# Residual projection with gated low-rank experts, then residual per-batch adapter product

A Trainium2 kernel in raw Bass, and a series of changes to it. Each change is traced through the code, then its result is given.

The kernel works on two spans of 1024 tokens: it forms the first layer from seven quarter-sized products per span, adds gated low-rank expert terms, and then multiplies each of the eight batch rows by its selected adapter weight. Each operand of the seven products, the expert terms and the second layer is split into a high part, made by the scalar engine, and a low part, made by the vector engine, and the tensor engine accumulates three matmuls per pair in the eight PSUM banks of `banks`. The sync engine loads raw rows, GpSimd adds the identity for the residual, and the scalar engine also copies sums out of PSUM and issues the keep, reload and store DMAs. Every ordering between engines is an explicit semaphore wait on a count. In the second layer output `o` uses bank `(o + 4) % 8`, the second half of the last output the next bank, and output buffer `o % OUTS`.

## The inputs

The reference program's inputs, by name, type and shape:

~~~text
x: float32 [8, 256, 1024]
itok_B_0_7: int32 [8]
itok_B_0_15: int32 [8]
L0_cond_W: float32 [1024, 1024]
L0_cond_Wr: float32 [8, 1024]
L0_cond_A: float32 [8, 16, 1024]
L0_cond_B: float32 [8, 1024, 16]
L1_cond_weight: float32 [16, 1024, 1024]
~~~

## The kernel

This version passes the check below. Parts that the changes do not touch are left out, as marked.

~~~python
import concourse.bass as bass
from concourse import mybir
from contextlib import ExitStack
def cond_resid_kernel(nc, x, lang_ids, adapter_ids, w0, wr, a, b, w1, out):
    F32 = mybir.dt.float32
    F32R = mybir.dt.float32r
    I32 = mybir.dt.int32
    U32 = mybir.dt.uint32
    ALU = mybir.AluOpType
    ACT = mybir.ActivationFunctionType
    NB, T, D = x.shape
    E, R, _ = a.shape
    NA = w1.shape[0]
    P = 128
    Q = 4
    S = P // Q
    DQ = D // Q
    M = D // P
    HM = M // 2
    HALF = 512
    XT = HALF // P
    TT = T // P
    SPANS = NB * T // (2 * HALF)
    ER = E * R
    FC = ER + E
    LANG_BIAS = 5.0
    SCALING = 2.0
    GATE_STEPS = 10
    WARM = 44
    FILL = 12
    assert ER == P and M == 8 and T == 2 * P and SPANS == 2 and HALF == HM * P
    ORDER = (1, 2, 6, 7, 5, 4, 3)
    AT = {i: j for j, i in enumerate(ORDER)}
    QUARTERS = ("11", "22", "21", "12")
    ADDED = ("11", "22", "12")
    def product_end(s, i, r=HM - 1):
        first = 16 * (7 * s + AT[i])
        return first + HM * (r + 1) if s == 0 and i in (1, 2) else first + 12 + r + 1
    def k_end(s, i, k):
        return 16 * (7 * s + AT[i]) + HM * (k + 1)
    def x_item(s, h, t):
        return ("x", s, h, t)
    GROUPS = 3
    NW1 = NB * M
    L1_OUTS = NB * 2 * TT
    OUTS = 4
    KEPT = 4
    RAW = 3
    RAW1 = 5
    EARLY = 9
    EARLY_TURNS = 8
    LOADS = ([("a",)] + [x_item(0, 0, t) for t in range(XT)] + [("w", m) for m in range(HM)] +
             [x_item(0, 1, t) for t in range(XT)] + [("w", m) for m in range(HM, M)] + [("b",)] +
             [x_item(1, h, t) for h in range(2) for t in range(XT)])
    N_LOADS = len(LOADS)
    SLOT = {item: k % RAW for k, item in enumerate(LOADS)}
    for n in range(NW1):
        SLOT["w1", n] = (N_LOADS + n) % RAW if n < EARLY else (n - EARLY + RAW) % RAW1
    ALL_LOADS = LOADS + [("w1", n) for n in range(NW1)]
    TURN_AT = {item: k for k, item in enumerate(ALL_LOADS)}
    FILLS, BEFORE = {}, {}
# ... lines 62 to 66 left out
    PIECES = [("xt", t) for t in range(XT)] + [("wt", r) for r in range(HM)]
# ... lines 68 to 74 left out
    PIECE_AT = {p: k for k, p in enumerate(PIECES)}
    RING = 8
    UNITS = []
# ... lines 78 to 83 left out
    UNIT_AT = {u: n for n, u in enumerate(UNITS)}
# ... lines 85 to 89 left out
    x1_kept = nc.dram_tensor("x1_kept", [NB, P, M, T], F32, kind="Internal").ap()
    ctx = ExitStack()
    with ctx:
        def sb(name, shape, dt=F32):
            return ctx.enter_context(nc.sbuf_tensor(name, shape, dt))
        def sem(name):
            return ctx.enter_context(nc.semaphore(name))
        OP = HM * HALF
        W_SHAPE, X_SHAPE, RING_SHAPE, B_SHAPE = [P, 10 * OP], [P, M, D], [P, RING, HALF], [P, 2, D]
        with nc.sbuf_tensor("weights_f32", W_SHAPE, F32) as weights_f, \
                nc.sbuf_tensor("turned_w_f32", X_SHAPE, F32) as turned_wf, \
                nc.sbuf_tensor("tokens_f32", X_SHAPE, F32) as tokens_f, \
                nc.sbuf_tensor("ring_f32", RING_SHAPE, F32) as ring_f, \
                nc.sbuf_tensor("lora_b_f32", B_SHAPE, F32) as lora_b_f, \
                nc.sbuf_tensor("lora_g_f32", B_SHAPE, F32) as lora_g_f:
# ... lines 105 to 123 left out
        GT = 2 * XT
# ... lines 125 to 133 left out
        banks = ctx.enter_context(nc.psum_tensor("banks", [P, 8, HALF], F32))
        PLACES = ("1h", "1l", "2h", "2l", "6l", "4h", "7h", "5h", "6h", "3h")
        def op_at(name):
            return PLACES.index(name) * OP
# ... lines 138 to 140 left out
        def quarter_w(i, r, of=turned_wf):
            return of[:, r + (HM if i in (4, 5) else 0), (HALF if i in (3, 4) else 0):][:, 0:HALF]
        def u_part(i, r, low):
            if low and i in (7, 5, 4, 3):
# ... lines 145 to 147 left out
        early_lo = weights[:, op_at("6h"):op_at("6h") + 2 * OP].rearrange("p (m f) -> p m f", m=M)
        b_turned = weights_f[:, op_at("3h"):op_at("3h") + D]
        bd_sum = weights_f[:, op_at("3h") + D:op_at("3h") + D + HALF]
        def s2_sum(r):
            return sums2[:, r]
        t2_early = weights_f[:, op_at("4h"):op_at("4h") + OP].rearrange("p (m f) -> p m f", m=HM)
        def quarter_x(h, m, of=tokens_f):
            return of[:, h * XT:(h + 1) * XT, m * P:(m + 1) * P]
        def half_x(h, t, last):
            return tokens_f[:, h * XT + t, last * HALF:(last + 1) * HALF]
        def own_place(i, k, of):
            h, m = {7: (1, k), 5: (0, k), 4: (0, HM + k), 3: (1, HM + k)}[i]
            return quarter_x(h, m, of)
        def unit(s, i, k, low, of=ring):
            return of[:, UNIT_AT[s, i, k, low] % RING].rearrange("p (t f) -> p t f", t=XT)
# ... lines 163 to 167 left out
            return unit(s, i, k, low)
        assert [UNIT_AT[0, 6, k, low] for k in range(HM) for low in range(2)] == list(range(RING))
        def t2_by_tile(t, low):
            return ring[:, low::2, t * P:(t + 1) * P]
        def sides(p):
            kind = p[0]
            if kind == "xt":
                t = p[1]
                cut = slice(t * P, (t + 1) * P)
                return (tokens_f[:, t].rearrange("p (m f) -> p m f", m=M), early_hi[:, :, cut], early_lo[:, :, cut])
            if kind == "wt":
                r = p[1]
                pairs = weights[:, 0:4 * OP].rearrange("p (i l r f) -> p i l r f", i=2, l=2, r=HM)
                return (turned_wf[:, r].rearrange("p (i f) -> p i f", i=2), pairs[:, :, 0, r], pairs[:, :, 1, r])
            if kind == "b":
                return b_turned, bT_hi, bT_lo
            if kind == "bd":
                return bd_sum, bd_hi[:], bd_lo[:]
            if kind == "u":
                _, i, r = p
                return s2_sum(r) if i == 6 else quarter_w(i, r), u_part(i, r, 0), u_part(i, r, 1)
            _, s, i, k = p
            if (s, i) == (0, 6):
                return t2_early[:, :, k * P:(k + 1) * P], t2_by_tile(k, 0), t2_by_tile(k, 1)
            if i in (1, 2):
                return quarter_x(0, (HM if i == 2 else 0) + k), unit(s, i, k, 0), unit(s, i, k, 1)
            src = unit(s, i, k, 1, ring_f) if i == 6 else own_place(i, k, tokens_f)
            return src, x_part(s, i, k, 0), x_part(s, i, k, 1)
        def main_bank(s, r):
            return banks[:, (4 * s + r) % 8, :]
        def side_bank(s, r):
            return banks[:, (4 * s + 4 + r) % 8, :]
        def feature_bank(s, h, t):
            return (0 if s else 4) + 2 * h + t // 2
        def features_of(s, h):
            at = feature_bank(s, h, 0)
            return banks[:, at:at + 2, 0:2 * FC]
        def gT_ps(s):
            at = 0 if s else 4
            return banks[:, at:at + 2, :]
# ... lines 208 to 263 left out
        l1_copied = sem("l1_copied")
        stored = [sem(f"stored{s}") for s in range(OUTS)]
        def quarter_at(s, quarter, r):
            return 16 * s + HM * QUARTERS.index(quarter) + r
        def added_at(s, quarter, r):
            return 12 * s + HM * ADDED.index(quarter) + r
        def featured_at(s, h, t):
            return GT * s + XT * h + t
        def w1_part(g, low):
            if g % GROUPS == 2:
                return turned_w[:, HM * low:HM * (low + 1)].rearrange("p s (m f) -> p (s m) f", m=2)
            at = 4 * OP * (g % GROUPS) + 2 * OP * low
            return weights[:, at:at + 2 * OP].rearrange("p (m f) -> p m f", m=M)
        def w1_dest(n, low):
            return w1_part(n // HM, low)[:, :, (n % HM) * P:(n % HM + 1) * P]
        W1_TURNS = 4
        TURN_SLOT = [n % 2 if n < EARLY_TURNS else (n - EARLY_TURNS + 2) % W1_TURNS for n in range(NW1)]
        TURN_BEFORE = [max((k for k in range(n) if TURN_SLOT[k] == TURN_SLOT[n]), default=None) for n in range(NW1)]
# ... lines 282 to 292 left out
            return lora_g_f[:] if row % 2 == 0 else sums2[:].rearrange("p (s a) f -> p s (a f)", s=2)
        def x1_stays(row, j):
            return row in (4, 5) and j == 1 or row in (6, 7) and j == 0
        def x1_source(row, j):
            if not x1_stays(row, j):
                return x1_landed(row)[:, j].rearrange("p (m t) -> p m t", t=T)
            home = stage if j else lora_b_f
            return home[:].rearrange("p a (b n t) -> p (a b) n t", b=2, t=T)[:, :, row % 2]
        def x1_half(row, low, j):
            return x1_place(row, low)[:, j].rearrange("p (m t) -> p m t", t=T)
        def x1_part(row, low):
            return x1_place(row, low).rearrange("p s (m f) -> p (s m) f", m=HM)
        def raw_tile(slot):
            return raw[:, slot] if slot < RAW else ring_f[:, 2 * (slot - RAW):2 * (slot - RAW) + 2]\
                .rearrange("p s f -> p (s f)")
        def result_parts(o):
            parts = 2 if o == L1_OUTS - 1 else 1
            return [slice(n * HALF // parts, (n + 1) * HALF // parts) for n in range(parts)]
        def l1_bank(o):
            return banks[:, (o + 4) % 8, :]
        block = ctx.enter_context(nc.Block())
        @block.sync
        def _(sp):
            def fill(item, rows):
                s = SLOT[item]
                for c in range(Q):
                    sp.dma_start(raw_tile(s)[c * S:(c + 1) * S, :].rearrange("p (q j) -> p q j", q=Q),
                                 rows[:, :, c * DQ:(c + 1) * DQ]).then_inc(raw_loaded[s], 16)
            def load(item):
                if BEFORE[item]:
                    sp.wait_ge(transposed, TURN_AT[BEFORE[item]] + 1)
                if item[0] == "b":
                    for c in range(Q):
                        sp.dma_start(raw_tile(SLOT[item])[c * S:(c + 1) * S, :].rearrange("p (e f) -> p e f", e=E // Q),
                                     b_pairs[c]).then_inc(raw_loaded[SLOT[item]], 16)
                elif item[0] == "a":
                    fill(item, a_rows[:, :].rearrange("(q s) d -> s q d", s=S))
                elif item[0] == "x":
                    t0 = item[1] * 2 * HALF + item[2] * HALF + item[3] * P
                    fill(item, x_rows[t0:t0 + P, :].rearrange("(q s) d -> s q d", s=S))
                else:
                    fill(item, w0.rearrange("(q m s) d -> m s q d", m=M, s=S)[item[1]])
            def load_w1(n):
                item = ("w1", n)
                if BEFORE[item]:
                    sp.wait_ge(transposed, TURN_AT[BEFORE[item]] + 1)
                else:
                    sp.wait_ge(steps, product_end(1, 3))
                fill(item, w1_rows[bass.ds(ids[n // M] * D, D), :].rearrange("(q m s) d -> m s q d", m=M, s=S)[n % M])
            for item in LOADS:
                load(item)
            sp.wait_ge(adapters_loaded, 16)
            ids = [sp.value_load(adapters[0:1, r:r + 1], min_val=0, max_val=NA - 1) for r in range(NB)]
            for n in range(NW1):
                load_w1(n)
        @block.gpsimd
        def _(pool):
            nc.gpsimd.memset(wr_raw, 0.0).then_inc(wr_zeroed, 1)
            nc.gpsimd.memset(ident[:], 0.0).then_inc(consts, 1)
            nc.gpsimd.iota(iota_i[:], [[1, E]], base=0, channel_multiplier=0).then_inc(consts, 1)
            pool.wait_ge(consts, 1)
            nc.gpsimd.affine_select(out=ident[:], in_=ident[:], compare_op=ALU.not_equal, fill=1.0, base=0,
                                    pattern=[[-1, P]], channel_multiplier=1).then_inc(consts, 1)
            pool.wait_ge(consts, 3)
            def add_ones(item):
                m = item[1] % M
                spot = raw_tile(SLOT[item]).rearrange("p (q j) -> p q j", q=Q)[:, :, m * S:(m + 1) * S]
                pool.wait_ge(raw_loaded[SLOT[item]], FILLS[item] * (Q * 16))
                nc.gpsimd.tensor_tensor(spot, spot, ident[:].rearrange("p (q j) -> p q j", q=Q), ALU.add)\
                    .then_inc(ones_added, 1)
            def make_t1(t):
                pool.wait_ge(transposed, TURN_AT[x_item(0, 1, t)] + 1)
                pool.wait_ge(featured, featured_at(0, 0, t) + 1)
                if t == 0:
                    pool.wait_ge(lo_done, PIECE_AT["wt", HM - 1] + 1)
                else:
                    pool.wait_ge(t2_done, t)
                nc.gpsimd.tensor_tensor(half_x(0, t, 0), half_x(1, t, 0), half_x(0, t, 0), ALU.subtract)\
                    .then_inc(t1_done, 1)
            for m in range(HM):
                add_ones(("w", m))
            make_t1(0)
            make_t1(1)
            make_t1(2)
            add_ones(("w", HM))
            make_t1(3)
            for r in range(1, HM):
                add_ones(("w", HM + r))
            def make_s1(r):
                pool.wait_ge(gate_steps, GATE_STEPS)
                a21, a22 = quarter_w(5, r), quarter_w(4, r)
                nc.gpsimd.tensor_tensor(a21, a21, a22, ALU.add).then_inc(s1_done, 1)
            for r in range(HM):
                make_s1(r)
            for n in range(NW1):
                add_ones(("w1", n))
        @block.vector
        def _(dve):
# ... lines 391 to 412 left out
            def low(p):
# ... lines 414 to 420 left out
                _, high_part, low_part = sides(p)
                nc.vector.tensor_tensor(low_part, sides(p)[0], high_part.bitcast(F32), ALU.subtract).then_inc(lo_done, 1)
            def lows(kind, *which):
                for r in range(HM):
# ... lines 425 to 431 left out
            def make_t2(s, k):
# ... lines 433 to 436 left out
                else:
                    dve.wait_ge(t1_done, 2 * XT)
                    dve.wait_ge(steps, k_end(*UNITS[UNIT_AT[1, 6, k, 1] - RING][0:3]))
                    dst, b22, t1 = unit(1, 6, k, 1, ring_f), quarter_x(1, HM + k), quarter_x(0, k)
                nc.vector.tensor_tensor(dst, b22, t1, ALU.subtract).then_inc(t2_done, 1)
            def make_t3(s, t):
                dve.wait_ge(featured, featured_at(s, 1, t) + 1)
# ... lines 444 to 446 left out
            def make_t4(s, k):
# ... lines 448 to 451 left out
                else:
                    b21, t2 = quarter_x(0, HM + k), unit(1, 6, k, 1, ring_f)
                nc.vector.tensor_tensor(b21, b21, t2, ALU.subtract).then_inc(t4_done, 1)
            def sum_bd():
                nc.vector.tensor_tensor(bd_sum, b_turned[:, 0:HALF], b_turned[:, HALF:D], ALU.subtract)\
                    .then_inc(bd_summed, 1)
            def make_s4(r):
                dve.wait_ge(s2_done, r + 1)
                a12 = quarter_w(3, r)
                nc.vector.tensor_tensor(a12, a12, s2_sum(r), ALU.subtract).then_inc(s4_done, 1)
            def make_s3(r):
                dve.wait_ge(transposed, TURN_AT["w", HM + r] + 1)
                dve.wait_ge(lo_done, PIECE_AT["wt", r] + 1)
                a11, a21 = quarter_w(7, r), quarter_w(5, r)
                nc.vector.tensor_tensor(a11, a11, a21, ALU.subtract).then_inc(s3_done, 1)
            def make_s2(r):
                dve.wait_ge(s3_done, r + 1)
                nc.vector.tensor_tensor(s2_sum(r), quarter_w(4, r), quarter_w(7, r), ALU.subtract).then_inc(s2_done, 1)
            def make_gates(s):
                at = lambda step: s * GATE_STEPS + step
# ... lines 472 to 482 left out
                dve.wait_ge(gate_steps, at(2))
                nc.vector.tensor_tensor(drop[:], top[:, :, 1], largest[:], ALU.subtract).then_inc(drop_ready, 1)
                for j in range(GT):
                    last_index = nc.vector.max_index(top_i[:, j, :], top[:, j, :], logits[:, j, :])
# ... lines 487 to 498 left out
                nc.vector.scalar_tensor_tensor(out=gate2[:], in0=second[:], scalar=SCALING, in1=share[:],
                                               op0=ALU.mult, op1=ALU.mult).then_inc(gate_steps, 1)
                dve.wait_ge(gate_steps, at(7))
                for hot, gate in ((hot1, gate1), (hot2, gate2)):
                    last_hot = nc.vector.tensor_tensor(hot, hot, gate[:].unsqueeze(2).to_broadcast([P, GT, E]),
                                                       ALU.mult)
                last_hot.then_inc(gate_steps, 1)
                dve.wait_ge(gate_steps, at(8))
                nc.vector.tensor_tensor(gates, hot1, hot2, ALU.add).then_inc(gate_steps, 1)
                dve.wait_ge(gate_steps, at(9))
                h = h_all[:, :, 0:ER].rearrange("p j (e r) -> p j e r", e=E)
                nc.vector.tensor_tensor(h, h, gates.unsqueeze(3).to_broadcast([P, GT, E, R]), ALU.mult)\
                    .then_inc(gate_steps, 1)
            def gT_low(s):
                dve.wait_ge(gT_hi_done, s + 1)
                nc.vector.tensor_tensor(gT_lo, gT_ps(s), gT_hi.bitcast(F32), ALU.subtract).then_inc(gT_done, 1)
            def add_p1(s, r):
                dve.wait_ge(steps, product_end(s, 2, r))
                dve.wait_ge(p1_copied, HM * s + r + 1)
                nc.vector.tensor_tensor(sums13[:, r], side_bank(s, r), sums13[:, r], ALU.add).then_inc(p1_added, 1)
            def add_up(s, quarter, r):
                dve.wait_ge(lora_done, quarter_at(s, quarter, r) + 1)
                if quarter == "11":
                    dve.wait_ge(p1_added, HM * s + r + 1)
                elif quarter == "22":
                    dve.wait_ge(u3_copied, HM * s + r + 1)
                else:
                    dve.wait_ge(u2_copied, HM * s + r + 1)
                e = quarter_at(s, quarter, r)
                if KEPT <= e < quarter_at(1, "12", 0):
                    dve.wait_ge(kept[e % KEPT], e // KEPT * 16)
                part = (sums2 if quarter == "12" else sums13)[:, r]
                nc.vector.tensor_tensor(kept_slot(e), side_bank(s, r), part, ALU.add).then_inc(summed_up, 1)
            def x1_low(row):
                for j in range(2):
                    dve.wait_ge(x1_hi_done, 2 * row + j + 1)
                    nc.vector.tensor_tensor(x1_half(row, 1, j), x1_source(row, j), x1_half(row, 0, j).bitcast(F32),
                                            ALU.subtract).then_inc(x1_ready, 1)
            def turn_w1(n):
                item = ("w1", n)
# ... lines 539 to 546 left out
            def low_w1(n):
                dve.wait_ge(w1_hi_done, n + 1)
                nc.vector.tensor_tensor(w1_dest(n, 1), w1_turn(n).rearrange("p (m f) -> p m f", m=M),
                                        w1_dest(n, 0).bitcast(F32), ALU.subtract).then_inc(w1_ready, 1)
            turn(("a",))
            turn(x_item(0, 0, 0))
# ... lines 553 to 622 left out
            def span(s):
                if s == 0:
                    lows("u", 5)
                low(("x", s, 5, 0))
                for r in range(HM):
                    add_up(s, "11", r)
                low(("x", s, 5, 1))
                low(("x", s, 5, 2))
                low(("x", s, 5, 3))
                if s:
                    turn_w1(0)
                    turn_w1(1)
                    low_w1(0)
                    turn_w1(2)
                    low_w1(1)
                    turn_w1(3)
                else:
                    sum_bd()
                    for t in range(XT):
                        make_t4(0, t)
                    low(("bd",))
                    lows("u", 4)
                lows("x", s, 4)
                if s:
                    low_w1(2)
                    turn_w1(4)
                    low_w1(3)
                    turn_w1(5)
                for r in range(HM):
                    add_up(s, "22", r)
                if s == 0:
                    lows("u", 3)
                lows("x", s, 3)
                if s == 0:
                    for t in range(XT):
                        turn(x_item(1, 0, t))
                else:
                    low_w1(4)
                    turn_w1(6)
                    low_w1(5)
                    turn_w1(7)
                    low_w1(6)
                    low_w1(7)
# ... lines 666 to 706 left out
        def _(act):
# ... lines 708 to 712 left out
            def high(p):
                kind = p[0]
                if kind == "xt":
                    act.wait_ge(transposed, TURN_AT[x_item(0, 0, p[1])] + 1)
                elif kind == "wt":
                    act.wait_ge(transposed, TURN_AT["w", p[1]] + 1)
                elif kind == "b":
                    act.wait_ge(transposed, TURN_AT["b",] + 1)
                elif kind == "bd":
                    act.wait_ge(bd_summed, 1)
                elif kind == "u":
                    _, i, r = p
                    if i == 6:
                        act.wait_ge(s2_done, r + 1)
                        act.wait_ge(steps, product_end(0, 1))
                    elif i == 7:
                        act.wait_ge(s3_done, r + 1)
                        act.wait_ge(steps, product_end(0, 1))
                    elif i == 5:
                        act.wait_ge(s1_done, r + 1)
                        act.wait_ge(steps, product_end(0, 2))
                    elif i == 4:
                        act.wait_ge(transposed, TURN_AT["w", HM + r] + 1)
                        act.wait_ge(t4_done, XT)
                    else:
                        act.wait_ge(s4_done, r + 1)
                        act.wait_ge(lo_done, PIECE_AT["bd",] + 1)
                else:
                    _, s, i, k = p
                    if i == 6:
                        act.wait_ge(t2_done, HM * s + k + 1)
                    elif i == 7:
                        act.wait_ge(t3_done, (s + 1) * XT)
                    elif i == 5:
                        act.wait_ge(t1_done, (s + 1) * XT)
                    elif i == 4:
                        act.wait_ge(t4_done, s * HM + (HM if s == 0 else k + 1))
                    else:
                        act.wait_ge(transposed, TURN_AT[x_item(s, 1 if i == 3 else 0, XT - 1)] + 1)
                    if UNIT_AT[s, i, k, 0] >= RING:
                        last = UNITS[UNIT_AT[s, i, k, 0] - RING]
                        act.wait_ge(steps, k_end(*last[0:3]))
                    if i in (1, 2):
                        last = UNITS[UNIT_AT[s, i, k, 1] - RING]
                        act.wait_ge(steps, k_end(*last[0:3]))
                nc.scalar.activation(sides(p)[1], sides(p)[0], ACT.Copy).then_inc(hi_done, 1)
            def highs(kind, *which):
                for r in range(HM):
                    high((kind, *which, r))
            def copy_h(s, h):
# ... lines 763 to 766 left out
                nc.scalar.activation(h_all[:, h * XT:(h + 1) * XT, :].rearrange("p (k i) f -> p k (i f)", i=2),
                                     features_of(s, h), ACT.Copy).then_inc(h_copied, 1)
            def exponentials(s):
                act.wait_ge(drop_ready, s + 1)
                nc.scalar.activation(second[:], drop[:], ACT.Exp).then_inc(second_ready, 1)
            def gT_high(s):
                act.wait_ge(gT_turned, s + 1)
                if s:
                    act.wait_ge(lora_done, 16)
                nc.scalar.activation(gT_hi, gT_ps(s), ACT.Copy).then_inc(gT_hi_done, 1)
            def copy_p1(s, r):
                act.wait_ge(steps, product_end(s, 1, r))
                if s:
                    act.wait_ge(summed_up, added_at(0, "22", r) + 1)
                nc.scalar.activation(sums13[:, r], main_bank(s, r), ACT.Copy).then_inc(p1_copied, 1)
            def copy_u2(s, r):
                act.wait_ge(steps, product_end(s, 6, r))
                if s:
                    act.wait_ge(summed_up, added_at(0, "12", r) + 1)
                else:
                    act.wait_ge(s4_done, r + 1)
                    act.wait_ge(lo_done, PIECE_AT["u", 6, r] + 1)
                nc.scalar.activation(sums2[:, r], main_bank(s, r), ACT.Copy).then_inc(u2_copied, 1)
            def copy_u3(s, r):
                act.wait_ge(steps, product_end(s, 7, r))
                act.wait_ge(summed_up, added_at(s, "11", r) + 1)
                nc.scalar.activation(sums13[:, r], main_bank(s, r), ACT.Copy).then_inc(u3_copied, 1)
            def keep(s, quarter, r):
                e = quarter_at(s, quarter, r)
# ... lines 796 to 801 left out
                act.dma_start(x1_kept[row:row + HALF // T, :, m, :].rearrange("n p t -> p n t"),
                              kept_slot(e).rearrange("p (n t) -> p n t", t=T)).then_inc(kept[e % KEPT], 16)
            def keep_all(s, quarter):
                for r in range(HM):
                    keep(s, quarter, r)
            def copy_c21(s, r):
                e = quarter_at(s, "21", r)
                act.wait_ge(lora_done, e + 1)
                act.wait_ge(kept[e % KEPT], e // KEPT * 16)
                nc.scalar.activation(kept_slot(e), main_bank(s, r), ACT.Copy).then_inc(c21_copied, 1)
            def load_x1(row):
                if row < 2:
                    act.wait_ge(steps, product_end(1, 4))
                elif row == 3:
                    act.wait_ge(summed_up, added_at(1, "12", HM - 1) + 1)
                elif row >= 4:
                    act.wait_ge(x1_ready, 2 * (row - 1))
                for slot in range(KEPT):
                    act.wait_ge(kept[slot], (HM if row < NB // 2 else HM + 2) * 16)
                if row < NB // 2:
                    act.dma_start(x1_landed(row).rearrange("p s f -> p (s f)"),
                                  x1_kept[row].rearrange("p m t -> p (m t)")).then_inc(x1_loaded[row % 2], 16)
                else:
                    j = 0 if x1_stays(row, 1) else 1
                    act.dma_start(x1_landed(row)[:, j], x1_kept[row, :, j * HM:(j + 1) * HM]
                                  .rearrange("p m t -> p (m t)")).then_inc(x1_loaded[row % 2], 16)
            def x1_high(row):
                act.wait_ge(x1_loaded[row % 2], (row // 2 + 1) * 16)
                if row == 1:
                    act.wait_ge(steps, product_end(1, 3))
                elif row >= 2:
                    act.wait_ge(l1_ready, (row - 1) * 2 * TT)
                if row == NB // 2:
                    act.wait_ge(c21_copied, 2 * HM)
                    act.wait_ge(summed_up, added_at(1, "12", HM - 1) + 1)
                for j in range(2):
                    nc.scalar.activation(x1_half(row, 0, j), x1_source(row, j), ACT.Copy).then_inc(x1_hi_done, 1)
            def high_w1(n):
                g = n // HM
                act.wait_ge(transposed, TURN_AT["w1", n] + 1)
                if g < GROUPS:
                    act.wait_ge(steps, product_end(1, (2, 4, 3)[g]))
                else:
                    act.wait_ge(l1_ready, (g - GROUPS + 1) * TT)
                nc.scalar.activation(w1_dest(n, 0), w1_turn(n).rearrange("p (m f) -> p m f", m=M), ACT.Copy)\
                    .then_inc(w1_hi_done, 1)
            def put_out(o):
                row, half, t = o // (2 * TT), o // TT % 2, o % TT
                s = o % OUTS
                act.wait_ge(l1_ready, o + 1)
                if o < OUTS:
                    act.wait_ge(summed_up, added_at(1, "22", HM - 1) + 1)
                else:
                    act.wait_ge(stored[s], o // OUTS * 16)
                dst = out_rows[row * T + t * P:row * T + (t + 1) * P, :]\
                    .rearrange("p (q h f) -> h p q f", q=Q, h=2)[half]
                parts = len(result_parts(o))
                for n in range(parts):
                    ks, fs = slice(n * HM // parts, (n + 1) * HM // parts), slice(n * P // parts, (n + 1) * P // parts)
                    act.wait_ge(l1_ready, o + n + 1)
                    nc.scalar.activation(sums13[:, s].rearrange("p (q k s) -> p q k s", q=Q, k=HM)[:, :, ks],
                                         l1_bank(o + n).rearrange("p (k q s) -> p q k s", q=Q, k=HM)[:, :, ks],
                                         ACT.Copy).then_inc(l1_copied, 1)
                    act.wait_ge(l1_copied, o + n + 1)
                    act.dma_start(dst[:, :, fs], sums13[:, s].rearrange("p (q f) -> p q f", q=Q)[:, :, fs])\
                        .then_inc(stored[s], 16)
            for t in range(XT):
                high(("xt", t))
            high(("wt", 0))
            high(("wt", 1))
            high(("wt", 2))
            copy_h(0, 0)
            high(("wt", 3))
            copy_p1(0, 0)
            copy_p1(0, 1)
            high(("x", 0, 6, 0))
            high(("x", 0, 6, 1))
            copy_p1(0, 2)
            high(("x", 0, 6, 2))
            copy_p1(0, 3)
            high(("x", 0, 6, 3))
# ... lines 883 to 891 left out
            def span(s):
                if s == 0:
                    highs("u", 5)
                highs("x", s, 5)
                for r in range(HM):
                    copy_u3(s, r)
                keep_all(s, "11")
                if s:
                    for n in range(4):
                        high_w1(n)
                else:
                    high(("bd",))
                    highs("u", 4)
                highs("x", s, 4)
                keep_all(s, "22")
                if s == 0:
                    highs("u", 3)
                highs("x", s, 3)
                if s:
                    load_x1(0)
                    load_x1(1)
                    high_w1(4)
                    high_w1(5)
                for r in range(HM):
                    copy_c21(s, r)
                if s == 0:
                    keep_all(s, "21")
                else:
                    high_w1(6)
                    high_w1(7)
                    x1_high(0)
            span(0)
            highs("x", 1, 1)
            keep_all(0, "12")
            copy_h(1, 0)
            copy_h(1, 1)
            exponentials(1)
            highs("x", 1, 2)
            for r in range(HM):
                copy_p1(1, r)
            highs("x", 1, 6)
            highs("x", 1, 7)
            for r in range(HM):
                copy_u2(1, r)
            gT_high(1)
            span(1)
            x1_high(1)
            high_w1(8)
            load_x1(3)
            high_w1(9)
            for o in range(L1_OUTS):
                for n in range(M + 2 + 2 * o, M + 2 + 2 * o + 2):
                    if n < NW1:
                        high_w1(n)
                put_out(o)
                row, last = o // (2 * TT), o % (2 * TT)
                if o == 0:
                    load_x1(2)
                elif last == 0 and row + 3 < NB:
                    load_x1(row + 3)
                elif last == 2 * TT - 1 and row + 2 < NB:
                    x1_high(row + 2)
            for s in range(OUTS):
                act.wait_ge(stored[s], sum(len(result_parts(o)) for o in range(s, L1_OUTS, OUTS)) * 16)
        @block.tensor
        def _(pe):
            pe.wait_ge(consts, 3)
            for _ in range(WARM):
                nc.tensor.matmul(banks[:, 0, 0:P], ident[:], ident[:], start=True, stop=True)
            def features(s, h):
                if s == 0 and h == 0:
                    pe.wait_ge(fac_done, 1)
                for t in range(XT):
                    if s and t % 2 == 0:
                        pe.wait_ge(c21_copied, 2 * h + t // 2 + 1)
                    pe.wait_ge(transposed, TURN_AT[x_item(s, h, t)] + 1)
                    xT = tokens_f[:, h * XT + t].rearrange("p (m f) -> p m f", m=M)
                    ps = banks[:, feature_bank(s, h, t), (t % 2) * FC:(t % 2 + 1) * FC]
                    for m in range(M):
                        mm = nc.tensor.matmul(ps, xT[:, m, :], fac[:, m, 0:FC], start=m == 0, stop=m == M - 1)
                    mm.then_inc(featured, 1)
            def step(s, i, k, r, bank, first):
                ps = bank.rearrange("p (t f) -> p t f", t=XT)
                u_hi, u_lo = (u_part(i, r, low)[:, k * P:(k + 1) * P] for low in range(2))
                x_hi, x_lo = x_part(s, i, k, 0), x_part(s, i, k, 1)
                nc.tensor.matmul(ps, u_hi, x_hi, start=first and k == 0, stop=False, skip_group_check=True)
                nc.tensor.matmul(ps, u_hi, x_lo, start=False, stop=False, skip_group_check=True)
                nc.tensor.matmul(ps, u_lo, x_hi, start=False, stop=k == HM - 1, skip_group_check=True)\
                    .then_inc(steps, 1)
            def lora(s, quarter, r):
                m = r + (HM if quarter[0] == "2" else 0)
                half = 1 if quarter[1] == "2" else 0
                ps = main_bank(s, r) if quarter == "21" else side_bank(s, r)
                c = slice(m * P, (m + 1) * P)
                b_hi, b_lo = (bd_hi[:, c], bd_lo[:, c]) if quarter == "12" else (bT_hi[:, c], bT_lo[:, c])
                nc.tensor.matmul(ps, b_hi, gT_hi[:, half, :], start=quarter == "11", stop=False, skip_group_check=True)
                nc.tensor.matmul(ps, b_hi, gT_lo[:, half, :], start=False, stop=False, skip_group_check=True)
                nc.tensor.matmul(ps, b_lo, gT_hi[:, half, :], start=False, stop=True,
                                 skip_group_check=True).then_inc(lora_done, 1)
            def turn_gated(s):
                pe.wait_ge(gate_steps, (s + 1) * GATE_STEPS)
                pe.wait_ge(p1_added, HM * s + 2)
                for j in range(GT):
                    turn_g = nc.tensor.transpose(gT_ps(s)[:, j // XT, (j % XT) * P:(j % XT + 1) * P],
                                                 h_all[:, j, 0:ER], ident[:])
                turn_g.then_inc(gT_turned, 1)
            def whole_piece(s, i, k):
                pe.wait_ge(lo_done, PIECE_AT["x", s, i, HM - 1 if (s, i) == (0, 6) else k] + 1)
                if s == 0 and k == 0:
                    pe.wait_ge(lo_done, PIECE_AT["u", i, HM - 1] + 1)
            def first_products():
                for r in range(HM):
                    pe.wait_ge(lo_done, PIECE_AT["wt", r] + 1)
                    for k in range(HM):
                        step(0, 1, k, r, main_bank(0, r), True)
                features(0, 1)
                for r in range(HM):
                    pe.wait_ge(h_copied, 1 + r // 2)
                    for k in range(HM):
                        step(0, 2, k, r, side_bank(0, r), True)
            def product(s, i, wait_bank, first, bank, ks=range(HM)):
                for k in ks:
                    whole_piece(s, i, k)
# ... lines 1015 to 1018 left out
            def span(s):
                product(s, 6, lambda r: pe.wait_ge(p1_copied, HM * s + r + 1), False, main_bank)
                product(s, 7, lambda r: pe.wait_ge(u2_copied, HM * s + r + 1), False, main_bank, range(2))
                turn_gated(s)
                product(s, 7, None, False, main_bank, range(2, HM))
                pe.wait_ge(gT_done, s + 1)
                pe.wait_ge(lo_done, PIECE_AT["b",] + 1)
                for r in range(HM):
                    pe.wait_ge(p1_added, HM * s + r + 1)
                    lora(s, "11", r)
                product(s, 5, lambda r: pe.wait_ge(summed_up, added_at(s, "11", r) + 1), True, side_bank)
                for r in range(HM):
                    lora(s, "22", r)
                product(s, 4, lambda r: pe.wait_ge(u3_copied, HM * s + r + 1), False, main_bank)
                for r in range(HM):
                    lora(s, "21", r)
                product(s, 3, lambda r: pe.wait_ge(summed_up, added_at(s, "22", r) + 1), False, side_bank)
                pe.wait_ge(lo_done, PIECE_AT["bd",] + 1)
                for r in range(HM):
                    lora(s, "12", r)
            features(0, 0)
            for _ in range(FILL):
                nc.tensor.matmul(banks[:, 0, 0:P], ident[:], ident[:], start=True, stop=True)
            first_products()
            span(0)
            features(1, 0)
            features(1, 1)
            product(1, 1, lambda r: pe.wait_ge(summed_up, added_at(0, "12", r) + 1), True, main_bank)
            product(1, 2, lambda r: pe.wait_ge(h_copied, 3 + r // 2), True, side_bank)
            span(1)
            for row in range(NB):
                pe.wait_ge(x1_ready, 2 * (row + 1))
                for j in range(2):
                    g = 2 * row + j
                    pe.wait_ge(w1_ready, (g + 1) * HM)
                    for t in range(TT):
                        o = g * TT + t
                        if o < HM:
                            pe.wait_ge(c21_copied, HM + o + 1)
                        elif o < 2 * HM:
                            pe.wait_ge(summed_up, added_at(1, "12", o - HM) + 1)
                        else:
                            pe.wait_ge(l1_copied, o - 7)
                        tok = slice(t * P, (t + 1) * P)
                        for n, cols in enumerate(result_parts(o)):
                            if n:
                                pe.wait_ge(l1_copied, o + n - 7)
                            for m in range(M):
                                x_hi, x_lo = x1_part(row, 0)[:, m, tok], x1_part(row, 1)[:, m, tok]
                                w_hi, w_lo = w1_part(g, 0)[:, m, cols], w1_part(g, 1)[:, m, cols]
                                ps = l1_bank(o + n)[:, cols]
                                nc.tensor.matmul(ps, x_hi, w_hi, start=m == 0, stop=False)
                                nc.tensor.matmul(ps, x_hi, w_lo, start=False, stop=False)
                                mm = nc.tensor.matmul(ps, x_lo, w_hi, start=False, stop=m == M - 1)
                            mm.then_inc(l1_ready, 1)
_INS = ['x', 'itok_B_0_7', 'itok_B_0_15', 'L0_cond_W', 'L0_cond_Wr', 'L0_cond_A', 'L0_cond_B', 'L1_cond_weight']
_OUTS = [((8, 256, 1024), 'float32')]
def kernel(**inputs):
    import numpy as _np
    import concourse.bacc as _bacc
    from concourse import mybir as _mybir
    from concourse.bass_utils import run_bass_kernel_spmd as _run
    nc = _bacc.Bacc("TRN2", target_bir_lowering=False, num_devices=1, dynamic_dma_scratch_size=1024)
    arrays, args = {}, []
    for name in _INS:
        a = _np.ascontiguousarray(inputs[name])
        arrays[f"in_{name}_dram"] = a
        args.append(nc.dram_tensor(f"in_{name}_dram", a.shape, _mybir.dt.from_np(a.dtype), kind="ExternalInput").ap())
    for i, (shape, dtype) in enumerate(_OUTS):
        dt = _mybir.dt.from_np(_np.dtype(dtype))
        args.append(nc.dram_tensor(f"out_{i}_dram", shape, dt, kind="ExternalOutput").ap())
    cond_resid_kernel(nc, *args)
    r = _run(nc, [arrays], core_ids=[0])
    got = tuple(r.results[0][f"out_{i}_dram"] for i in range(len(_OUTS)))
    return got[0]
~~~

## The check

Each version is built for the chip and then run in the instruction-level simulator with its race detector on. The run must end, and the outputs must be finite and agree with the reference within bounds. A version can fail by a data race (a PSUM bank conflict among them), a semaphore race, a deadlock, NaN or inf, wrong values, a read of memory that it has not written, or a refusal by the build. The simulator fills memory that was never written with NaN and refuses most reads of bytes that still belong to an earlier tile.

## Change 1, to the kernel above

~~~diff
--- before.py
+++ after.py
@@ -305,9 +305,6 @@
         def raw_tile(slot):
             return raw[:, slot] if slot < RAW else ring_f[:, 2 * (slot - RAW):2 * (slot - RAW) + 2]\
                 .rearrange("p s f -> p (s f)")
-        def result_parts(o):
-            parts = 2 if o == L1_OUTS - 1 else 1
-            return [slice(n * HALF // parts, (n + 1) * HALF // parts) for n in range(parts)]
         def l1_bank(o):
             return banks[:, (o + 4) % 8, :]
         block = ctx.enter_context(nc.Block())
@@ -511,7 +508,7 @@
                     .then_inc(gate_steps, 1)
             def gT_low(s):
                 dve.wait_ge(gT_hi_done, s + 1)
-                nc.vector.tensor_tensor(gT_lo, gT_ps(s), gT_hi.bitcast(F32), ALU.subtract).then_inc(gT_done, 1)
+                nc.vector.tensor_tensor(gT_lo[:], gT_ps(s), gT_hi[:].bitcast(F32), ALU.subtract).then_inc(gT_done, 1)
             def add_p1(s, r):
                 dve.wait_ge(steps, product_end(s, 2, r))
                 dve.wait_ge(p1_copied, HM * s + r + 1)
@@ -853,18 +850,13 @@
                     act.wait_ge(summed_up, added_at(1, "22", HM - 1) + 1)
                 else:
                     act.wait_ge(stored[s], o // OUTS * 16)
+                nc.scalar.activation(sums13[:, s].rearrange("p (q k s) -> p q k s", q=Q, k=HM),
+                                     l1_bank(o).rearrange("p (k q s) -> p q k s", q=Q, k=HM),
+                                     ACT.Copy).then_inc(l1_copied, 1)
+                act.wait_ge(l1_copied, o + 1)
                 dst = out_rows[row * T + t * P:row * T + (t + 1) * P, :]\
                     .rearrange("p (q h f) -> h p q f", q=Q, h=2)[half]
-                parts = len(result_parts(o))
-                for n in range(parts):
-                    ks, fs = slice(n * HM // parts, (n + 1) * HM // parts), slice(n * P // parts, (n + 1) * P // parts)
-                    act.wait_ge(l1_ready, o + n + 1)
-                    nc.scalar.activation(sums13[:, s].rearrange("p (q k s) -> p q k s", q=Q, k=HM)[:, :, ks],
-                                         l1_bank(o + n).rearrange("p (k q s) -> p q k s", q=Q, k=HM)[:, :, ks],
-                                         ACT.Copy).then_inc(l1_copied, 1)
-                    act.wait_ge(l1_copied, o + n + 1)
-                    act.dma_start(dst[:, :, fs], sums13[:, s].rearrange("p (q f) -> p q f", q=Q)[:, :, fs])\
-                        .then_inc(stored[s], 16)
+                act.dma_start(dst, sums13[:, s].rearrange("p (q f) -> p q f", q=Q)).then_inc(stored[s], 16)
             for t in range(XT):
                 high(("xt", t))
             high(("wt", 0))
@@ -952,7 +944,7 @@
                 elif last == 2 * TT - 1 and row + 2 < NB:
                     x1_high(row + 2)
             for s in range(OUTS):
-                act.wait_ge(stored[s], sum(len(result_parts(o)) for o in range(s, L1_OUTS, OUTS)) * 16)
+                act.wait_ge(stored[s], L1_OUTS // OUTS * 16)
         @block.tensor
         def _(pe):
             pe.wait_ge(consts, 3)
@@ -1060,17 +1052,13 @@
                         else:
                             pe.wait_ge(l1_copied, o - 7)
                         tok = slice(t * P, (t + 1) * P)
-                        for n, cols in enumerate(result_parts(o)):
-                            if n:
-                                pe.wait_ge(l1_copied, o + n - 7)
-                            for m in range(M):
-                                x_hi, x_lo = x1_part(row, 0)[:, m, tok], x1_part(row, 1)[:, m, tok]
-                                w_hi, w_lo = w1_part(g, 0)[:, m, cols], w1_part(g, 1)[:, m, cols]
-                                ps = l1_bank(o + n)[:, cols]
-                                nc.tensor.matmul(ps, x_hi, w_hi, start=m == 0, stop=False)
-                                nc.tensor.matmul(ps, x_hi, w_lo, start=False, stop=False)
-                                mm = nc.tensor.matmul(ps, x_lo, w_hi, start=False, stop=m == M - 1)
-                            mm.then_inc(l1_ready, 1)
+                        for m in range(M):
+                            x_hi, x_lo = x1_part(row, 0)[:, m, tok], x1_part(row, 1)[:, m, tok]
+                            w_hi, w_lo = w1_part(g, 0)[:, m, :], w1_part(g, 1)[:, m, :]
+                            nc.tensor.matmul(l1_bank(o), x_hi, w_hi, start=m == 0, stop=False)
+                            nc.tensor.matmul(l1_bank(o), x_hi, w_lo, start=False, stop=False)
+                            mm = nc.tensor.matmul(l1_bank(o), x_lo, w_hi, start=False, stop=m == M - 1)
+                        mm.then_inc(l1_ready, 1)
 _INS = ['x', 'itok_B_0_7', 'itok_B_0_15', 'L0_cond_W', 'L0_cond_Wr', 'L0_cond_A', 'L0_cond_B', 'L1_cond_weight']
 _OUTS = [((8, 256, 1024), 'float32')]
 def kernel(**inputs):
~~~

The change computes, copies and stores the last output tile whole like the others, removing `result_parts`, and adds `[:]` to `gT_lo` and `gT_hi` in `gT_low`. Two things are to be checked: whether every wait on `l1_ready`, `l1_copied` and `stored` names a count that the remaining increments reach at the right moment, and whether `gT_lo[:]` and `gT_hi[:].bitcast(F32)` match `gT_ps(s)` in shape.

After the edit the tensor engine raises `l1_ready` once per `o`, 32 times in all. `put_out(o)` waits for `o + 1`, at most 32; `x1_high(7)` asks for 24 and `high_w1(63)` for (15 - 3 + 1) * 2 = 26. `put_out` raises `l1_copied` once per `o` and waits for `o + 1` before its store reads `sums13[:, s]`. Before output `o` >= 8 the tensor engine waits for `o - 7` copies, which takes in output `o - 8`, the previous user of bank `(o + 4) % 8`. Each `stored[s]` receives eight DMAs: `put_out(31)` waits for 7 * 16 = 112 and the closing loop for 32 // 4 * 16 = 128. Every count is reached, and each stands for the work it guards.

`gT_ps(s)` is `banks[:, at:at + 2, :]`, so 128 by 2 by 512. `gT_high` fills `gT_hi` from that view, and `lora` slices both tensors as `[:, half, :]` with `half` 0 or 1. A bare `[:]` keeps every axis whole, so the three operands of the subtraction still match.

Verdict: it passes the check.

Result: the version passed the check.

## Change 2, to the kernel above

~~~diff
--- before.py
+++ after.py
@@ -860,7 +860,7 @@
                     ks, fs = slice(n * HM // parts, (n + 1) * HM // parts), slice(n * P // parts, (n + 1) * P // parts)
                     act.wait_ge(l1_ready, o + n + 1)
                     nc.scalar.activation(sums13[:, s].rearrange("p (q k s) -> p q k s", q=Q, k=HM)[:, :, ks],
-                                         l1_bank(o + n).rearrange("p (k q s) -> p q k s", q=Q, k=HM)[:, :, ks],
+                                         l1_bank(o).rearrange("p (k q s) -> p q k s", q=Q, k=HM)[:, :, ks],
                                          ACT.Copy).then_inc(l1_copied, 1)
                     act.wait_ge(l1_copied, o + n + 1)
                     act.dma_start(dst[:, :, fs], sums13[:, s].rearrange("p (q f) -> p q f", q=Q)[:, :, fs])\
@@ -1066,7 +1066,7 @@
                             for m in range(M):
                                 x_hi, x_lo = x1_part(row, 0)[:, m, tok], x1_part(row, 1)[:, m, tok]
                                 w_hi, w_lo = w1_part(g, 0)[:, m, cols], w1_part(g, 1)[:, m, cols]
-                                ps = l1_bank(o + n)[:, cols]
+                                ps = l1_bank(o)[:, cols]
                                 nc.tensor.matmul(ps, x_hi, w_hi, start=m == 0, stop=False)
                                 nc.tensor.matmul(ps, x_hi, w_lo, start=False, stop=False)
                                 mm = nc.tensor.matmul(ps, x_lo, w_hi, start=False, stop=m == M - 1)
~~~

The change places both halves of the last output tile in the one bank `l1_bank(o)`, where the second half previously used `l1_bank(o + n)`. Two things are to be checked: whether the second half's matmuls are kept apart from the activation in `put_out` that reads the first half, and whether the second `start=True` leaves the first half's finished sums intact in that bank.

For `o` = 31 the first part's matmuls write columns 0 to 255 of bank (31 + 4) % 8 = 3, and the last of them raises `l1_ready` to 32. `put_out(31)` waits for 32 and starts its activation on those columns. The tensor engine meanwhile waits for `l1_copied` at 31 + 1 - 7 = 25, which is the copy of output 24. The copy of the first half raises `l1_copied` to 32, so the wait for 25 does not cover it. The second part's matmuls into columns 256 to 511 of bank 3 and the scalar read of bank 3 are unordered.

The second `start=True` clears written-bits over the whole 2 KiB bank but leaves the data, and its group names only the upper 256 columns. The first half has finished accumulating, so its sums stay intact.

Disjoint columns do not help the first place: the Trainium skill's PSUM page states that two engines on one bank and quadrant collide whatever the bytes, and a colliding read can return wrong data. The version races on bank 3.

Verdict: it fails with a data race.

Result: the version failed with a data race.

~~~text
PsumBankConflict: PSUM bank conflict (core 0): Activation READ(banks) and the earlier PE WRITE(banks) both use PSUM bank 3, partitions 0-31, and nothing orders them: the earlier instruction is PE instruction #1756 and engine Activation is only synchronized with PE instructions through #1736. Two engines may not access one 2048-byte PSUM bank within the same 32-partition quadrant at the same time, reads included and whether or not their bytes overlap (here partitions 0-127 on PE and 0-127 on Activation): the bank is one single-ported RAM per partition and the hardware does not arbitrate. On trn2 the NEFF runs to completion and NRT reports TRAINIUM_NC_ERROR_TYPE_PSUM_COLLISION (NRT_EXEC_COMPLETED_WITH_ERR, code 1004), a colliding read can return corrupted data and a colliding Activation or DVE write is mostly dropped; measured for every pairing of a PE write, an Activation read or write and a DVE read or write in one block, clean across quadrants and across banks. Order the two with a semaphore wait, or put them on different banks. (neuron-cc's scheduler fences such pairs, in a pass concourse does not run; Tile serializes the accesses to each PSUM bank.)
[cut]
~~~

## Change 3, to the kernel above

~~~diff
--- before.py
+++ after.py
@@ -1060,9 +1060,7 @@
                         else:
                             pe.wait_ge(l1_copied, o - 7)
                         tok = slice(t * P, (t + 1) * P)
-                        for n, cols in enumerate(result_parts(o)):
-                            if n:
-                                pe.wait_ge(l1_copied, o + n - 7)
+                        for cols in result_parts(o):
                             for m in range(M):
                                 x_hi, x_lo = x1_part(row, 0)[:, m, tok], x1_part(row, 1)[:, m, tok]
                                 w_hi, w_lo = w1_part(g, 0)[:, m, cols], w1_part(g, 1)[:, m, cols]
~~~

The change removes the tensor engine's wait on `l1_copied` before the second part of the last output tile. Two things are to be checked: whether `put_out` has finished copying the earlier output from the bank that `l1_bank(o + n)` reuses before the second part's first matmul, and whether the final `w1_ready` count, through the place of `high_w1` in the scalar order, is reached only after that copy.

The removed line asked for `l1_copied` 31 + 1 - 7 = 25, the copy of output 24 out of bank 4. For `g` = 15 the tensor engine still waits for `w1_ready` 64, hence for `high_w1(63)`. The scalar loop calls that at `o` = 26, behind `put_out(24)`, which itself waits for `l1_copied` 25. Both places hold.

The loop header decides instead. `for cols in result_parts(o):` no longer binds `n`, yet `ps = l1_bank(o + n)[:, cols]` reads it. Python takes it from `cond_resid_kernel`, where `for n in range(NW1)` left 63. Output 0 goes to bank (63 + 4) % 8 = 3 in place of 4.

Bank 3 is `side_bank(1, 3)`, which `add_up(1, "12", 3)` reads on the vector engine. At `o` = 0 the `c21_copied` wait for 5 frees bank 4; the `summed_up` wait for `added_at(1, "12", 3) + 1` = 24 stands at `o` = 7. No wait before output 0 counts that read, and its matmuls race with it. `put_out(0)` would also read the wrong bank, 4, once these matmuls raise `l1_ready`, while output 1's matmuls write bank (1 + 63 + 4) % 8 = 4 with no wait for that copy.

Verdict: it fails with a data race.

Result: the version failed with a data race.

~~~text
PsumBankConflict: PSUM bank conflict (core 0): DVE READ(banks) and the earlier PE WRITE(banks) both use PSUM bank 3, partitions 0-31, and nothing orders them: the earlier instruction is PE instruction #971 and engine DVE is only synchronized with PE instructions through #968. Two engines may not access one 2048-byte PSUM bank within the same 32-partition quadrant at the same time, reads included and whether or not their bytes overlap (here partitions 0-127 on PE and 0-127 on DVE): the bank is one single-ported RAM per partition and the hardware does not arbitrate. On trn2 the NEFF runs to completion and NRT reports TRAINIUM_NC_ERROR_TYPE_PSUM_COLLISION (NRT_EXEC_COMPLETED_WITH_ERR, code 1004), a colliding read can return corrupted data and a colliding Activation or DVE write is mostly dropped; measured for every pairing of a PE write, an Activation read or write and a DVE read or write in one block, clean across quadrants and across banks. Order the two with a semaphore wait, or put them on different banks. (neuron-cc's scheduler fences such pairs, in a pass concourse does not run; Tile serializes the accesses to each PSUM bank.)
[cut]
~~~
